# A change to a kernel

A Trainium2 kernel in Tile for eight cores. Each change is traced through the code before it is run; then its result is given, and at the end why.

## The inputs

From the reference program:

~~~python
kernel_name = 'mk_adaln_ffn_d1_seqx_r8_3f3190'
~~~

The reference program's inputs, by name, type and shape, before any split over the cores:

~~~text
x: bfloat16 [8, 256, 128]
cond_8: bfloat16 [8, 8]
L0_cond_skill_gate: bfloat16 [8, 128, 512]
L0_cond_skill_up: bfloat16 [8, 128, 512]
L0_cond_skill_down: bfloat16 [8, 512, 128]
L0_cond_shared_gate: bfloat16 [128, 512]
L0_cond_shared_up: bfloat16 [128, 512]
L0_cond_shared_down: bfloat16 [512, 128]
L0_ffn_shared_w1: bfloat16 [256, 128]
L0_ffn_shared_w2: bfloat16 [128, 256]
L0_ffn_expert_w1: bfloat16 [8, 256, 128]
L0_ffn_expert_w2: bfloat16 [8, 128, 256]
L0_ffn_router_w: bfloat16 [8, 128]
L0_ffn_ln_gamma: bfloat16 [128]
L0_ffn_ln_beta: bfloat16 [128]
~~~

## The kernel

This version passes the check below.

~~~python
from concourse import bass, mybir
from concourse.libnrt import ArmIdentity
from concourse.masks import make_identity
from concourse.kernels.custom_comms.operand import get_peer_info
BF = mybir.dt.bfloat16
F32 = mybir.dt.float32
U32 = mybir.dt.uint32
ACT = mybir.ActivationFunctionType
ALU = mybir.AluOpType
AX = mybir.AxisListType
ENG = mybir.EngineType
CORES = ("core_a", "core_b", "hbm")
def input_shard_spec():
    return {
        "x": (CORES, None, None),
        "cond_8": (CORES, None),
        "L0_ffn_expert_w1": (CORES, None, None),
        "L0_ffn_expert_w2": (CORES, None, None),
        "L0_ffn_shared_w1": (CORES, None),
        "L0_ffn_shared_w2": (CORES, None),
    }
def kernel(tc, ins, outs):
    nc = tc.nc
    ins = {k: v[:] for k, v in ins.items()}
    out = outs[0][:]
    PE, V, S, G, SP = nc.tensor, nc.vector, nc.scalar, nc.gpsimd, nc.sync
    skill = [ins["L0_cond_skill_" + n] for n in ("gate", "up", "down")]
    shared = [ins["L0_cond_shared_" + n] for n in ("gate", "up", "down")]
    arms = {}
    for k in range(128):
        a = ArmIdentity(k, n=128)
        arms[a.logical] = a
    with (
        tc.sbuf_pool(name="c", bufs=1) as cp,
        tc.sbuf_pool(name="w", bufs=4) as wp,
        tc.psum_pool(name="ps", bufs=2) as ps,
        tc.psum_pool(name="pa", bufs=1) as pa,
    ):
        wall = cp.tile([128, 8, 512], BF, name="wall")
        wall2 = cp.tile([128, 8, 64], BF, name="wall2")
        wloc = cp.tile([128, 512], BF, name="wloc")
        wloc2 = cp.tile([128, 64], BF, name="wloc2")
        osb = [cp.tile([128, 128], BF, name=f"osb{t}") for t in range(2)]
        gath = [cp.tile([32, 8, 4, 128], BF, name=f"gath{t}") for t in range(2)]
        own = cp.tile([32, 4, 128], BF, name="own")
        lg = cp.tile([128, 8], BF, name="lg")
        x_sb = cp.tile([128, 256], BF, name="x_sb")
        raw = cp.tile([128, 768], BF, name="raw")
        mw = [[cp.tile([128, 512], BF, name=f"m{m}{n}") for n in "gud"] for m in range(3)]
        rw = cp.tile([128, 128], BF, name="rw")
        gam = cp.tile([128, 128], BF, name="gam")
        bet = cp.tile([128, 128], BF, name="bet")
        one = cp.tile([128, 128], BF, name="one")
        sm = cp.tile([128, 4], F32, name="sm")
        ident = cp.tile([128, 128], BF, name="ident")
        ident2 = cp.tile([128, 128], BF, name="ident2")
        iota = cp.tile([128, 8], U32, name="iota")
        mhalf = cp.tile([128, 1], F32, name="mhalf")
        warm = cp.tile([128, 1], F32, name="warm")
        qa = cp.tile([128, 768], BF, name="qa")
        qb = cp.tile([128, 768], BF, name="qb")
        wz = cp.tile([128, 512], BF, name="wz")
        cn = cp.tile([128, 4], F32, name="cn")
        sel = cp.tile([128, 3, 2, 128], BF, name="sel")
        with tc.manual_schedule(engines={ENG.PE, ENG.DVE, ENG.Activation, ENG.Pool, ENG.SP}):
            make_identity(nc, ident[:])
            G.iota(iota[:], [[1, 8]], base=0, channel_multiplier=0)
            G.memset(mhalf[:], -0.5)
            G.dma_start(out=raw[0:32, 512:640], in_=ins["L0_ffn_shared_w1"])
            G.dma_start(out=raw[32:48, 512:768], in_=ins["L0_ffn_shared_w2"])
            SP.dma_start(out=lg[:], in_=ins["cond_8"].broadcast_to([128, 8]))
            SP.dma_start(out=x_sb[:], in_=ins["x"][0].rearrange("(p t) d -> p (t d)", t=2))
            SP.dma_start(out=raw[:, 0:256], in_=ins["L0_ffn_expert_w1"][0].rearrange("(p j) d -> p (j d)", j=2))
            SP.dma_start(out=mw[2][0][:], in_=shared[0])
            SP.dma_start(out=raw[:, 256:512], in_=ins["L0_ffn_expert_w2"][0])
            SP.dma_start(out=mw[2][1][:], in_=shared[1])
            V.memset(warm[:], 0.0)
            V.memset(wz[:].bitcast(U32), 0)
            V.memset(raw[0:32, 640:768], 0.0)
            V.memset(cn[:, 0:1], 0.5 / 256)
            V.memset(cn[:, 1:2], -0.5 / 256)
            V.memset(cn[0:32, 0:1], 0.5 / 128)
            V.memset(cn[0:32, 1:2], -0.5 / 128)
            V.memset(sm[:], 0.0)
            V.memset(one[:], 1.0)
            V.memset(sel[:].bitcast(U32), 0)
            V.memset(bet[:].bitcast(U32), 0)
            V.memset(rw[:].bitcast(U32), 0)
            V.memset(qa[:, 512:768].bitcast(U32), 0)
            V.memset(qb[:, 512:768].bitcast(U32), 0)
            cctx = tc.collective(
                replica_groups=[list(range(8))], shared_outs=[wall[:], wall2[:], gath[0][:], gath[1][:]], sems=4
            )
            with cctx as cc:
                s_w, s_w2, s_o = cc.sems[0], cc.sems[1], cc.sems[2:]
                S.activation(warm[:], warm[:], ACT.Gelu_apprx_tanh)
                mx = cp.tile([128, 8], BF, name="mx")
                ix = cp.tile([128, 8], U32, name="ix")
                df = cp.tile([128, 1], F32, name="df")
                th = cp.tile([128, 1], F32, name="th")
                wt = cp.tile([128, 2], F32, name="wt")
                V.max(out=mx[:], in_=lg[:])
                V.max_index(out=ix[:], in_max=mx[:], in_values=lg[:])
                V.tensor_tensor(out=df[:], in0=mx[:, 0:1], in1=mx[:, 1:2], op=ALU.subtract)
                def skill_src(n, v):
                    src = skill[n][bass.ds(v, 1)]
                    return (
                        src.rearrange("o h i -> (o h) i") if n < 2
                        else src.rearrange("o (p c) h -> (o p) (c h)", c=4)
                    )
                for e, eng in ((0, SP), (1, G)):
                    v = eng.value_load(ix[0:1, e : e + 1], min_val=0, max_val=7)
                    for n in range(3):
                        if e == 0 and n == 2:
                            SP.dma_start(out=rw[0:8, :], in_=ins["L0_ffn_router_w"])
                            SP.dma_start(out=mw[2][2][:], in_=shared[2].rearrange("(p c) h -> p (c h)", c=4))
                        eng.dma_start(out=mw[e][n][:], in_=skill_src(n, v))
                SP.dma_start(out=gam[:], in_=ins["L0_ffn_ln_gamma"].unsqueeze(0).broadcast_to([128, 128]))
                SP.dma_start(out=bet[0:1, :], in_=ins["L0_ffn_ln_beta"].unsqueeze(0))
                wps = pa.tile([128, 512], F32, name="wps", tag="f")
                def spin(n, cols=512):
                    for _ in range(n):
                        PE.matmul(wps[:, :cols], lhsT=wz[:, 0:128], rhs=wz[:, :cols], start=True, stop=True)
                spin(5)
                xT = cp.tile([128, 256], BF, name="xT")
                ptx = pa.tile([128, 2, 128], BF, name="ptx", tag="pt")
                for t in range(2):
                    PE.transpose(ptx[:, t, :], x_sb[:, t * 128 : (t + 1) * 128], ident[:])
                hp = cp.tile([128, 4], F32, name="hp")
                hn = cp.tile([128, 4], F32, name="hn")
                junk = cp.tile([128, 256], BF, name="junk")
                def q_half(lo, hi, c):
                    V.tensor_scalar(hp[:, lo:hi], sm[:, lo:hi], c, 0.5e-5, ALU.mult, ALU.max)
                    V.tensor_scalar(hn[:, lo:hi], sm[:, lo:hi], -c, -0.5e-5, ALU.mult, ALU.min)
                def q_cmp(i, neg, W=V):
                    lo, hi = ((0, 128), (128, 256), (256, 512), (512, 768))[i]
                    P = 48 if i == 3 else 128
                    q, h, op = ((qa, hp, ALU.is_gt), (qb, hn, ALU.is_lt))[neg]
                    W.tensor_scalar(q[:P, lo:hi], raw[:P, lo:hi], h[:P, i : i + 1], h[:P, i : i + 1], op, ALU.mult)
                def q_mm(out_ap, sl, r0=0, r1=128):
                    for k, q in enumerate((qa, qb)):
                        PE.matmul(out_ap, lhsT=q[:, sl], rhs=ident2[:, r0:r1], start=(k == 0), stop=(k == 1))
                y = [pa.tile([128, 128], F32, name=f"y{t}", tag=f"y{t}") for t in range(2)]
                hids = {}
                gps, ups, gas = {}, {}, {}
                def mm_g(m, t):
                    gps[m, t] = gp = ps.tile([128, 4, 128], F32, name="gp", tag="g")
                    for c in range(4):
                        PE.matmul(
                            gp[:, c, :], lhsT=mw[m][0][:, c:512:4], rhs=xT[:, t * 128 : (t + 1) * 128], start=True, stop=True
                        )
                def mm_u(m, t):
                    ups[m, t] = up = (pa if (m, t) == (1, 1) else ps).tile(
                        [128, 4, 128], F32, name="up", tag="f" if (m, t) == (1, 1) else "u"
                    )
                    for c in range(4):
                        PE.matmul(
                            up[:, c, :], lhsT=mw[m][1][:, c:512:4], rhs=xT[:, t * 128 : (t + 1) * 128], start=True, stop=True
                        )
                def gelu(m, t):
                    gas[m, t] = ga = wp.tile([128, 512], BF, name="ga", bufs=6)
                    S.activation(ga[:], gps[m, t][:].rearrange("p a b -> p (a b)"), ACT.Gelu_apprx_tanh)
                def mul(m, t, part=None):
                    if part in (None, 0):
                        hids[m, t] = wp.tile([128, 512], BF, name="hid", bufs=6)
                    c = slice(0, 512) if part is None else slice(part * 256, part * 256 + 256)
                    hv = hids[m, t][:, c]
                    u = ups[m, t][:].rearrange("p a b -> p (a b)")[:, c]
                    if m == 2:
                        V.tensor_tensor(out=hv, in0=gas[m, t][:, c], in1=u, op=ALU.mult)
                    else:
                        V.scalar_tensor_tensor(hv, gas[m, t][:, c], wt[:, m : m + 1], u, ALU.mult, ALU.mult)
                def down(m, t, cs=(0, 1, 2, 3)):
                    for c in cs:
                        k = slice(c * 128, (c + 1) * 128)
                        PE.matmul(
                            y[t][:], lhsT=hids[m, t][:, k], rhs=mw[m][2][:, k],
                            start=(m == 2 and c == 0), stop=(m == 1 and c == 3),
                        )
                V.tensor_scalar(ident2[:], ident[:], 2.0, None, ALU.mult)
                V.tensor_reduce(
                    sm[:, 0:2], raw[:, 0:256].rearrange("p (j d) -> p j d", j=2), AX.X, ALU.add,
                    apply_absolute_value=True,
                )
                for t in range(2):
                    S.copy(
                        xT[:, t * 128 : (t + 1) * 128].rearrange("d (f e q) -> d e q f", f=2, e=2),
                        ptx[:, :, t * 64 : (t + 1) * 64].rearrange("d e (q f) -> d e q f", f=2),
                    )
                S.activation(junk[:], raw[:, 256:512], ACT.Abs, accum_out=sm[:, 2:3])
                S.activation(th[:], df[:], ACT.Tanh, scale=0.5)
                q_half(0, 2, 0.5 / 128)
                q_cmp(0, 0)
                q_cmp(0, 1)
                q_cmp(1, 0)
                q_cmp(1, 1)
                q_half(2, 3, 0.5 / 256)
                q_cmp(2, 0, G)
                mm_g(2, 0)
                gelu(2, 0)
                mm_g(2, 1)
                gelu(2, 1)
                mm_u(2, 0)
                mm_u(2, 1)
                q_cmp(2, 1)
                pq = pa.tile([128, 4, 128], F32, name="pq", tag="pt")
                for j in range(2):
                    q_mm(pq[:, j, :], slice(j * 128, (j + 1) * 128))
                S.copy(wloc[:, 0:256], pq[:, 0:2].rearrange("p a b -> p (a b)"))
                mul(2, 0)
                V.tensor_scalar(wt[:, 0:1], th[:], 0.5, 0.5, ALU.mult, ALU.add)
                V.tensor_scalar(wt[:, 1:2], th[:], -0.5, 0.5, ALU.mult, ALU.add)
                mul(2, 1)
                mm_g(0, 0)
                gelu(0, 0)
                mm_g(0, 1)
                gelu(0, 1)
                mm_u(0, 0)
                mul(0, 0)
                for j in range(2):
                    q_mm(pq[:, 2 + j, :], slice(256 + j, 512, 2))
                S.copy(wloc[:, 256:512], pq[:, 2:4].rearrange("p a b -> p (a b)"))
                inc = cc.remote_dma_broadcast_einops(wall[:], wloc[:], remote_sem=s_w, repeat="R p f -> S p R f")
                mm_g(1, 0)
                gelu(1, 0)
                mm_u(0, 1)
                mul(0, 1, 0)
                mm_g(1, 1)
                gelu(1, 1)
                rwp = pa.tile([128, 8], F32, name="rwp", tag="pt")
                PE.matmul(rwp[:], lhsT=rw[:], rhs=ident[:, 0:8], start=True, stop=True)
                mm_u(1, 0)
                mul(1, 0)
                mul(0, 1, 1)
                mm_u(1, 1)
                rwT = cp.tile([128, 8], BF, name="rwT")
                S.copy(rwT[:], rwp[:])
                S.activation(junk[:48, :], raw[:48, 512:768], ACT.Abs, accum_out=sm[:48, 3:4])
                S.activation(warm[:], warm[:], ACT.Silu)
                down(2, 0)
                down(0, 0)
                down(1, 0)
                down(2, 1)
                down(0, 1)
                st = cp.tile([128, 2, 6], F32, name="st")
                mv = cp.tile([128, 2, 2], F32, name="mv")
                ve = cp.tile([128, 2], F32, name="ve")
                rs = cp.tile([128, 2], F32, name="rs")
                cen = cp.tile([128, 2, 128], BF, name="cen")
                dg = cp.tile([128, 2, 128], BF, name="dg")
                hT = [cp.tile([128, 128], BF, name=f"hT{t}") for t in range(2)]
                gm = cp.tile([128, 2], F32, name="gm")
                oh = cp.tile([128, 2, 8], U32, name="oh")
                dgt = cp.tile([128, 2, 128], BF, name="dgt")
                def ln_stats(t):
                    V.bn_stats(st[:, t, :], y[t][:])
                    V.bn_aggr(mv[:, t, :], st[:, t, :])
                def ln_pow(t):
                    V.tensor_scalar(ve[:, t : t + 1], mv[:, t, 1:2], 1e-5, None, ALU.add)
                    G.tensor_tensor(out=rs[:, t : t + 1], in0=ve[:, t : t + 1], in1=mhalf[:], op=ALU.pow)
                def ln_cen(t):
                    V.scalar_tensor_tensor(cen[:, t, :], y[t][:], mv[:, t, 0:1], gam[:], ALU.subtract, ALU.mult)
                def ln_diag(t):
                    V.tensor_scalar(dg[:, t, :], ident[:], rs[:, t : t + 1], None, ALU.mult)
                pth = {}
                def ln_beta(t):
                    pth[t] = pa.tile([128, 128], F32, name=f"pth{t}", tag=("pt", "y1")[t])
                    PE.matmul(pth[t][:], lhsT=bet[:], rhs=one[:], start=True, stop=False)
                def ln_out(t):
                    p = pth[t]
                    PE.matmul(p[:], lhsT=cen[:, t, :], rhs=dg[:, t, :], start=False, stop=True)
                    (S.copy if t == 0 else V.tensor_copy)(hT[t][:], p[:])
                def router(t):
                    lp = pa.tile([128, 8], F32, name=f"lp{t}", tag="pt")[:]
                    m8, d8, t8, n8, e8 = (cp.tile([128, 8], F32, name=f"{n}{t}") for n in ("m8", "d8", "t8", "n8", "e8"))
                    i8 = cp.tile([128, 8], U32, name=f"i8{t}")
                    ss = cp.tile([128, 2], F32, name=f"ss{t}")
                    PE.matmul(lp, lhsT=hT[t][:], rhs=rwT[:], start=True, stop=True)
                    yield
                    V.max(out=m8[:], in_=lp)
                    yield
                    V.max_index(out=i8[:], in_max=m8[:], in_values=lp)
                    yield
                    V.tensor_tensor(out=d8[:], in0=lp, in1=m8[:, 0:1].broadcast_to([128, 8]), op=ALU.subtract)
                    S.activation(t8[:], d8[:], ACT.Tanh, scale=0.5)
                    yield
                    V.tensor_tensor(out=oh[:, t, :], in0=iota[:], in1=i8[:, 0:1].broadcast_to([128, 8]), op=ALU.is_equal)
                    yield
                    V.tensor_scalar(n8[:], t8[:], -1.0, 1.0, ALU.mult, ALU.add)
                    yield
                    V.reciprocal(n8[:], n8[:])
                    yield
                    V.scalar_tensor_tensor(e8[:], t8[:], 1.0, n8[:], ALU.add, ALU.mult, accum_out=ss[:, 0:1])
                    yield
                    V.reciprocal(gm[:, t : t + 1], ss[:, 0:1])
                    yield
                    V.tensor_scalar(dgt[:, t, :], ident[:], gm[:, t : t + 1], None, ALU.mult)
                    yield
                units = [(0, 1), (2, 3), (4, 5), (6, 7), (8,)]
                sv = {}
                zi = [0]
                def w1_of(e, j):
                    if e == 8:
                        return wsh[:, j * 128 : (j + 1) * 128]
                    return wall[:, e, j * 128 : (j + 1) * 128]
                def w2_of(e, j):
                    if e == 8:
                        return wall2[:, :, 32 + 16 * j : 48 + 16 * j]
                    return wall[:, e, 256 + j * 128 : 384 + j * 128]
                def ffn1(u, t):
                    n = zi[0]
                    zp = (pa if n % 3 == 2 else ps).tile([128, 2, 2, 128], F32, name="zp", tag=("g", "g", "y0")[n % 3])
                    for k, e in enumerate(units[u]):
                        for j in range(2):
                            PE.matmul(zp[:, k, j, :], lhsT=w1_of(e, j), rhs=hT[t][:], start=True, stop=True)
                    zi[0] += 1
                    n = len(units[u])
                    s = wp.tile([128, 2, 2, 128], BF, name="s", bufs=10)
                    for k in (0, 1) if (u, t) == (3, 1) else (slice(0, n),):
                        si, so = zp[:, k], s[:, k]
                        flat = "p b c -> p (b c)" if len(so.shape) == 3 else "p a b c -> p (a b c)"
                        S.activation(so.rearrange(flat), si.rearrange(flat), ACT.Silu)
                    sv[u, t] = s
                fin = {}
                oi = [0]
                def fin_start(t):
                    fin[t] = pa.tile([128, 128], F32, name=f"fin{t}", tag=("f", "pt")[t])
                    PE.matmul(fin[t][:], lhsT=xT[:, t * 128 : (t + 1) * 128], rhs=ident[:], start=True, stop=False)
                def ffn2(u, t):
                    s = sv[u, t]
                    n = oi[0]
                    oi[0] += 1
                    op = (pa if n % 3 == 2 else ps).tile([128, 2, 128], F32, name="op", tag=("u", "u", "y1")[n % 3])
                    for k, e in enumerate(units[u]):
                        for j in range(2):
                            PE.matmul(op[:, k, :], lhsT=s[:, k, j, :], rhs=w2_of(e, j), start=(j == 0), stop=(j == 1))
                    if (u, t) == (3, 1):
                        for k in range(2):
                            V.copy_predicated(
                                sel[:, 2, k, :], oh[:, t, 2 * u + k : 2 * u + k + 1].broadcast_to([128, 128]), op[:, k, :]
                            )
                    else:
                        V.copy_predicated(
                            sel[:, t], oh[:, t, 2 * u : 2 * u + 2].unsqueeze(2).broadcast_to([128, 2, 128]), op[:]
                        )
                def finish(t):
                    for j in range(2):
                        PE.matmul(fin[t][:], lhsT=sv[4, t][:, 0, j, :], rhs=w2_of(8, j), start=False, stop=False)
                    acc = [(t, 0), (t, 1)] + ([(2, 0), (2, 1)] if t else [])
                    for i, (q, k) in enumerate(acc):
                        PE.matmul(fin[t][:], lhsT=dgt[:, t, :], rhs=sel[:, q, k, :], start=False, stop=i == len(acc) - 1)
                    S.copy(osb[t][:], fin[t][:])
                ln_beta(0)
                wps = ps.tile([128, 512], F32, name="wps2", tag="g")
                spin(2)
                mul(1, 1, 0)
                down(1, 1, (0, 1))
                ln_stats(0)
                ln_pow(0)
                ln_cen(0)
                G.tensor_scalar(hp[:, 3:4], sm[:, 3:4], cn[:, 0:1], 0.5e-5, ALU.mult, ALU.max)
                G.tensor_scalar(hn[:, 3:4], sm[:, 3:4], cn[:, 1:2], -0.5e-5, ALU.mult, ALU.min)
                q_cmp(3, 0, G)
                ln_diag(0)
                ln_out(0)
                mul(1, 1, 1)
                down(1, 1, (2, 3))
                q_cmp(3, 1)
                cc.wait_inc(s_w, inc, acquire=[wall[:]])
                r0, r1 = router(0), router(1)
                def step(r, n=1):
                    for _ in range(n):
                        next(r)
                step(r0)
                ffn1(0, 0)
                ln_stats(1)
                ln_pow(1)
                ffn1(1, 0)
                ln_cen(1)
                step(r0)
                ln_diag(1)
                step(r0)
                ffn1(2, 0)
                pq2 = pa.tile([128, 64], F32, name="pq2", tag="f")
                q_mm(pq2[:, 0:48], slice(512, 640), 0, 48)
                q_mm(pq2[:, 48:64], slice(640, 768), 32, 48)
                S.copy(wloc2[:], pq2[:])
                inc2 = cc.remote_dma_broadcast_einops(wall2[:], wloc2[:], remote_sem=s_w2, repeat="R p f -> S p R f")
                ln_beta(1)
                ln_out(1)
                cc.wait_inc(s_w2, inc2, acquire=[wall2[:]])
                wsh = cp.tile([128, 256], BF, name="wsh")
                G.tensor_copy(wsh[:].rearrange("p (r i) -> p r i", r=8), wall2[:, :, 0:32])
                step(r0)
                step(r1)
                step(r0, 2)
                step(r1)
                step(r0)
                step(r1)
                step(r0, 2)
                step(r1, 2)
                ffn1(3, 0)
                ffn2(0, 0)
                step(r0)
                fin_start(0)
                ffn2(1, 0)
                step(r1)
                ffn1(0, 1)
                ffn2(2, 0)
                step(r1)
                ffn1(1, 1)
                ffn2(3, 0)
                step(r1)
                ffn1(4, 0)
                ffn1(2, 1)
                fin_start(1)
                ffn2(0, 1)
                step(r1)
                ffn1(3, 1)
                ffn2(1, 1)
                step(r1)
                ffn1(4, 1)
                ffn2(2, 1)
                ffn2(3, 1)
                finish(0)
                finish(1)
                for arm in tc.SwitchCoreId([ENG.Pool, ENG.SP, ENG.DVE]):
                    me = arm.logical % 8
                    root = arms[arm.logical - me]
                    peer = get_peer_info(arm.pa, root.pa)
                    mask = peer.peer_dma_mask
                    for t in range(2):
                        if me:
                            cc.remote_dma_fused([
                                bass.RemoteDMATransfer(
                                    pieces=[
                                        (
                                            [bass.Src(osb[t][b * 32 : b * 32 + 32, :])],
                                            [bass.Dst(
                                                gath[t][:, me, b, :], rid=peer.peer_routing_id, pnc=peer.peer_pid,
                                                write_sem=s_o[t].sem,
                                            )],
                                        )
                                        for b in range(4)
                                    ],
                                    dma_engine_mask=mask, alu_op=0,
                                )
                            ])
                        else:
                            dst = out.rearrange("r (t q b) d -> t q r (b d)", t=2, b=4)[t]
                            src = gath[t][:].rearrange("q r b d -> q r (b d)")
                            for b in range(4):
                                V.tensor_copy((own if t else gath[0][:, 0])[:, b, :], osb[t][b * 32 : b * 32 + 32, :])
                            if t:
                                SP.dma_start(out=dst[:, 0], in_=own[:].rearrange("q b d -> q (b d)"))
                            cc.wait_inc(s_o[t], 3 * 16 + 4 * 8, acquire=[gath[t][:]])
                            SP.dma_start(out=dst[:, t:], in_=src[:, t:])
~~~

## The check

Each version is built for the chip and then run in the instruction-level simulator with its race detector on. The run must end, and the outputs must be finite and agree with the reference within bounds. A version can fail by a data race, a semaphore race, a deadlock, NaN or inf, wrong values, a read of memory that it has not written, or a refusal by the build. The simulator fills memory that was never written with NaN and refuses most reads of bytes that still belong to an earlier tile. Tile gives a tile its slot at its first write; tiles of one tag take their slots in the order in which the code first writes them, while other ready work may be reordered; a deadlock over slots is found when the kernel is built.

## Change 1, to the kernel above

~~~diff
--- before.py
+++ after.py
@@ -187,6 +187,7 @@
                         xT[:, t * 128 : (t + 1) * 128].rearrange("d (f e q) -> d e q f", f=2, e=2),
                         ptx[:, :, t * 64 : (t + 1) * 64].rearrange("d e (q f) -> d e q f", f=2),
                     )
+                S.activation(junk[:48, :], raw[:48, 512:768], ACT.Abs, accum_out=sm[:48, 3:4])
                 S.activation(junk[:], raw[:, 256:512], ACT.Abs, accum_out=sm[:, 2:3])
                 S.activation(th[:], df[:], ACT.Tanh, scale=0.5)
                 q_half(0, 2, 0.5 / 128)
@@ -207,9 +208,8 @@
                 for j in range(2):
                     q_mm(pq[:, j, :], slice(j * 128, (j + 1) * 128))
                 S.copy(wloc[:, 0:256], pq[:, 0:2].rearrange("p a b -> p (a b)"))
+                V.tensor_scalar(wt[:, 0:1], th[:], 0.5, 0.5, ALU.mult, ALU.add)
                 mul(2, 0)
-                V.tensor_scalar(wt[:, 0:1], th[:], 0.5, 0.5, ALU.mult, ALU.add)
-                V.tensor_scalar(wt[:, 1:2], th[:], -0.5, 0.5, ALU.mult, ALU.add)
                 mul(2, 1)
                 mm_g(0, 0)
                 gelu(0, 0)
@@ -221,21 +221,25 @@
                     q_mm(pq[:, 2 + j, :], slice(256 + j, 512, 2))
                 S.copy(wloc[:, 256:512], pq[:, 2:4].rearrange("p a b -> p (a b)"))
                 inc = cc.remote_dma_broadcast_einops(wall[:], wloc[:], remote_sem=s_w, repeat="R p f -> S p R f")
+                hq = (hp, ALU.mult, 0.5e-5, ALU.max), (hn, ALU.mult, -0.5e-5, ALU.min)
+                for k, (h, op0, lim, op1) in enumerate(hq):
+                    G.tensor_scalar(h[:, 3:4], sm[:, 3:4], cn[:, k : k + 1], lim, op0, op1)
+                q_cmp(3, 0, G)
+                mm_u(0, 1)
+                V.tensor_scalar(wt[:, 1:2], th[:], -0.5, 0.5, ALU.mult, ALU.add)
+                mul(0, 1)
                 mm_g(1, 0)
                 gelu(1, 0)
-                mm_u(0, 1)
-                mul(0, 1, 0)
+                mm_u(1, 0)
+                mul(1, 0)
                 mm_g(1, 1)
                 gelu(1, 1)
                 rwp = pa.tile([128, 8], F32, name="rwp", tag="pt")
                 PE.matmul(rwp[:], lhsT=rw[:], rhs=ident[:, 0:8], start=True, stop=True)
-                mm_u(1, 0)
-                mul(1, 0)
-                mul(0, 1, 1)
                 mm_u(1, 1)
+                mul(1, 1)
                 rwT = cp.tile([128, 8], BF, name="rwT")
                 S.copy(rwT[:], rwp[:])
-                S.activation(junk[:48, :], raw[:48, 512:768], ACT.Abs, accum_out=sm[:48, 3:4])
                 S.activation(warm[:], warm[:], ACT.Silu)
                 down(2, 0)
                 down(0, 0)
@@ -351,21 +355,20 @@
                         PE.matmul(fin[t][:], lhsT=dgt[:, t, :], rhs=sel[:, q, k, :], start=False, stop=i == len(acc) - 1)
                     S.copy(osb[t][:], fin[t][:])
                 ln_beta(0)
+                down(1, 1)
                 wps = ps.tile([128, 512], F32, name="wps2", tag="g")
-                spin(2)
-                mul(1, 1, 0)
-                down(1, 1, (0, 1))
+                spin(3)
                 ln_stats(0)
                 ln_pow(0)
                 ln_cen(0)
-                G.tensor_scalar(hp[:, 3:4], sm[:, 3:4], cn[:, 0:1], 0.5e-5, ALU.mult, ALU.max)
-                G.tensor_scalar(hn[:, 3:4], sm[:, 3:4], cn[:, 1:2], -0.5e-5, ALU.mult, ALU.min)
-                q_cmp(3, 0, G)
+                V.bn_stats(st[:, 1, :], y[1][:])
                 ln_diag(0)
                 ln_out(0)
-                mul(1, 1, 1)
-                down(1, 1, (2, 3))
+                V.bn_aggr(mv[:, 1, :], st[:, 1, :])
+                ln_pow(1)
+                ln_cen(1)
                 q_cmp(3, 1)
+                ln_diag(1)
                 cc.wait_inc(s_w, inc, acquire=[wall[:]])
                 r0, r1 = router(0), router(1)
                 def step(r, n=1):
@@ -373,27 +376,21 @@
                         next(r)
                 step(r0)
                 ffn1(0, 0)
-                ln_stats(1)
-                ln_pow(1)
                 ffn1(1, 0)
-                ln_cen(1)
-                step(r0)
-                ln_diag(1)
-                step(r0)
+                ln_beta(1)
+                ln_out(1)
                 ffn1(2, 0)
                 pq2 = pa.tile([128, 64], F32, name="pq2", tag="f")
                 q_mm(pq2[:, 0:48], slice(512, 640), 0, 48)
                 q_mm(pq2[:, 48:64], slice(640, 768), 32, 48)
                 S.copy(wloc2[:], pq2[:])
                 inc2 = cc.remote_dma_broadcast_einops(wall2[:], wloc2[:], remote_sem=s_w2, repeat="R p f -> S p R f")
-                ln_beta(1)
-                ln_out(1)
                 cc.wait_inc(s_w2, inc2, acquire=[wall2[:]])
                 wsh = cp.tile([128, 256], BF, name="wsh")
                 G.tensor_copy(wsh[:].rearrange("p (r i) -> p r i", r=8), wall2[:, :, 0:32])
+                step(r0, 3)
+                step(r1)
                 step(r0)
-                step(r1)
-                step(r0, 2)
                 step(r1)
                 step(r0)
                 step(r1)
~~~

### Trace

1. The hunks in order.
 - Hunk 1: the Abs sum of `raw[:48, 512:768]` into `sm[:48, 3:4]` moves up the ACT queue, before the Abs of `raw[:, 256:512]`.
 - Hunk 2: the write of `wt[:, 0:1]` goes ahead of `mul(2, 0)`; the write of `wt[:, 1:2]` leaves this place.
 - Hunk 3: the Pool writes of `hp/hn[:, 3:4]` and `q_cmp(3, 0, G)` move up; `mm_u(0, 1)`, `mul(0, 1)`, `mm_u(1, 0)`, `mul(1, 0)`, `mul(1, 1)` are reordered and no longer split. Tags u, f, g, pt.
 - Hunk 4: `down(1, 1)` becomes whole, `spin(3)` replaces `spin(2)`, and the LN chain for t=1 comes before the `s_w` wait. Buffers `st`, `mv`, `ve`, `rs`, `cen`, `dg`, bank y1.
 - Hunk 5: `ln_beta(1)` and `ln_out(1)` move ahead of `ffn1(2, 0)`, and the `step(r0)` / `step(r1)` calls are regrouped.

2. Hunk 1: are all 48x256 elements of `raw[:48, 512:768]` written? `raw[0:32, 512:640]` and `raw[32:48, 512:768]` come by Pool DMAs, and `V.memset(raw[0:32, 640:768], 0.0)` covers the rest. `V.memset(sm[:], 0.0)` is issued before the accumulators write. `junk` is written twice on ACT and never read. Tile adds the waits; nothing here depends on a later ACT instruction.

3. Hunk 2: `wt[:, 0:1]` reads `th`, written by the Tanh ACTIVATE well before in ACT order. `mul(2, t)` takes the `m == 2` branch and does not read `wt`. The first reader of `wt[:, 0:1]` is `mul(0, 0)`, after the write. `wt[:, 1:2]` is first read by `mul(1, 0)`, and its new write precedes that in DVE order.

4. Hunk 3, Pool part. The loop has k=0: `hp`, `cn[:, 0:1]`, mult, 0.5e-5, max; k=1: `hn`, `cn[:, 1:2]`, mult, -0.5e-5, min. These equal the two removed lines. `cn[:, 0:2]` is memset before. All operands are in SBUF, so Pool, which has no PSUM access, may run them. `q_cmp(3, 0, G)` writes `qa[:48, 512:768]`, whose other rows were zeroed. `q_cmp(3, 1)` on DVE reads `hn[:, 3:4]`, written by Pool earlier in the code, so Tile orders it.

5. Can the slots of tag u (two) cycle? First writes: up(2,0), up(2,1), up(0,0), up(0,1), up(1,0). up(0,1) needs `mul(2, 1)`, and up(1,0) needs `mul(0, 0)`; both stand earlier on DVE and depend on earlier PE and ACT work. Tag f: wps, then up(1,1), then pq2, which needs `mul(1, 1)`, now issued well before. Tag g: gp(1,0) needs `gelu(0, 0)`, gp(1,1) needs `gelu(0, 1)`, both earlier. Tag hid has 6 buffers for 6 tiles, and each `mul` with `part=None` allocates its own. No cycle.

6. Hunk 4. `down(1, 1)` covers c=0..3 and sets `stop` at c=3; `mul(1, 1)` has written the whole `hid`. wps2 takes the slot of gp(1,0), released by `gelu(1, 0)`. Its `wz` operand is still zero and live, so three spins instead of two change only time. `V.bn_stats(st[:, 1, :], y[1][:])` follows the closing matmul through Tile's dependency. `bn_aggr`, `ve`, the Pool `pow`, `ln_cen(1)`, `ln_diag(1)` appear in producer order; DVE waits on Pool's `rs`, and Pool's earlier work waits on nothing later on DVE. `ln_stats(1)` is fully replaced by the two separate calls.

7. Hunk 5, banks. pth1 takes y1 after `bn_stats` and `ln_cen(1)` have read `y[1]`; both now precede it. `hT[1]` is copied by DVE before the router step that reads it. The zp with n=2 in `ffn1(2, 0)` takes y0 after `ln_stats(0)` and `ln_cen(0)`. This order builds no loop. The engine that executes `cc.wait_inc` is not printed; nothing above needs it.

8. Hunk 5, the generator. `router` has 10 yields: 1 `lp` matmul, 2 `max`, 3 `max_index`, 4 `d8` and Tanh, 5 `oh`, 6 `n8`, 7 reciprocal, 8 `e8`, 9 `gm`, 10 `dgt`. Do the calls still add up to ten?
 - Before, r0: 1, 1, 1 around the ffn1 calls, then 1, 2, 1, 2, and 1 after `ffn2(0, 0)`: 1+1+1+1+2+1+2+1 = 10.
 - After, r0: `step(r0)` = 1; `step(r0, 3)` = 4; `step(r0)` = 5; `step(r0)` = 6; `step(r0, 2)` = 8; the one after `ffn2(0, 0)` = 9.
 - r1 after: 1, 1, 1, 2 and then five single steps: 10.
 The diff removes 1+1+2 of r0 and adds 3, so r0 is one short.

9. What does the missing tenth step hold? `V.tensor_scalar(dgt[:, t, :], ident[:], gm[:, t : t + 1], None, ALU.mult)` for t=0. Step 9 is the last run, so `gm[:, 0:1]` is written and `dgt[:, 0, :]` is not. Does any other line write it? `dgt` has no memset, and r1 writes only `dgt[:, 1, :]`. `finish(0)` reads `lhsT=dgt[:, t, :]` with t=0 twice, with `sel[:, 0, k, :]`. Those 128x128 bf16 bytes were never written.

10. Does the order of the remaining steps break something sooner? The lp1 matmul (r1 step 1) shares tag pt with lp0, whose last reader is `d8` in r0 step 4; `step(r0, 3)` reaches 4 first. `oh[:, 0]` (step 5) precedes `ffn2(0, 0)`. fin1 on pt comes after r1 step 5, past the last read of lp1. Thus the build and the run proceed to `finish(0)`.

11. Forecast: slot order, operands and semaphores look sound, and no fault earlier than `finish(0)` appears. There the matmul takes `dgt[:, 0, :]`, memory no instruction has written, on every schedule and every core. The same bytes hold the NaN fill. The read of never-written memory is met first.

Verdict before the run: it reads memory that it has not written, or goes out of bounds (chance of passing: 2 in 100).

### Result

The version read memory that it had not written, or went out of bounds.

~~~text
concourse.bass_interp.WorkerFailure: Worker process crashed during simulation: 1 (exit code 1), 2 (exit code 1), 4 (exit code 1), 5 (exit code 1), 6 (exit code 1), 7 (exit code 1), 8 (exit code 1)
Worker 1 raised RuntimeError: Attempt to read data for sbuf tensor dgt_380 (id: 74) accessed memory that's uninitialized
(The other workers' errors are in this exception's `raised`, and on stderr.)
~~~

## Trying a fix

Steps 8 and 9 of the trace found it: the message's `dgt_380` is `dgt`, whose t=0 half `router(0)` leaves unwritten after nine of ten steps. Worker 1 refuses that read. One more `r0` step is needed before `finish(0)`; `step(r0, 3)`, the change's own line, is the place.

~~~diff
--- before.py
+++ after.py
@@ -389,5 +389,5 @@
                 wsh = cp.tile([128, 256], BF, name="wsh")
                 G.tensor_copy(wsh[:].rearrange("p (r i) -> p r i", r=8), wall2[:, :, 0:32])
-                step(r0, 3)
+                step(r0, 4)
                 step(r1)
                 step(r0)
~~~

The `r0` calls now give 1+4+1+1+2+1 = 10, and `r1` keeps its ten, so neither generator runs past its last yield. The last `step(r0)` writes `dgt[:, 0, :]` before `finish(0)`. `d8` of `r0` still precedes the matmul into lp1, so tag pt closes no cycle. The remaining risk is a second fault hidden behind the crash, in the reordered y1, f or u slots; the traced orders look sound. Chance of passing: 93 in 100.

The patched version passed the check.

The run confirms that `step(r0, 4)` ends the fault: the patched version passed, so no second fault showed under this check; it was not run on a chip. The patch cures, since the missing write is now emitted, and it gives up no part of the change. Raising the later `step(r0, 2)` to three would also reach ten before `finish(0)`, but that was not run.

## Why change 1 failed

The deciding rule comes from the code: `router` is a Python generator, and a statement in it is emitted only when a `next` reaches it. Before the change the `r0` calls added up to its ten yields. A chip would be harmed too (not run): TensorE would multiply the selected expert outputs by leftover SBUF bytes instead of the diagonal gate, spoiling `osb[0]`.

The trace in hindsight. The forecast was right, by the true cause. Step 8 decided it by counting `r0` against ten yields; recounted, it holds, as do `r1`'s ten. Step 9 rightly found no other writer of `dgt[:, 0, :]`.

Step 7 is wrong to look for an engine in "The engine that executes `cc.wait_inc` is not printed": by default it executes nothing and holds no engine; later uses of the `acquire=` buffers wait. The slip had no effect on the finding.

The result settles that the build passed. It shows no failure from slots or semaphores before this read; the patched version's pass closes those doubts under the check. Step 11's "every core" follows from the code, though the message lists seven workers and prints one error.

To carry over. Where a change regroups the `next` calls on a generator that emits instructions, add up the advances of each generator and compare them with its yields. Then check that the statement before the last yield is still emitted before its reader.
